# A change to a kernel

A Trainium2 kernel in raw Bass. Each change is traced through the code before it is run; then its result is given, and at the end why.

## The inputs

From the reference program:

~~~python
kernel_name = 'mk_vit_tower_d1_tok_img1024_r4_a1b711'
~~~

The reference program's inputs, by name, type and shape:

~~~text
x: float32 [16, 512, 256, 4]
L0_tok_weight: float32 [256, 4]
L0_tok_weighted_sum: float32 [256, 256]
L0_attn_wq: float32 [256, 1024]
L0_attn_wk: float32 [256, 1024]
L0_attn_wv: float32 [256, 1024]
L0_attn_wo: float32 [1024, 256]
L0_attn_proj: float32 [64, 64]
L0_attn_w1: float32 [256, 1024]
L0_attn_b1: float32 [1024]
L0_attn_w2: float32 [1024, 256]
L0_attn_b2: float32 [256]
L0_attn_g1: float32 [256]
L0_attn_beta1: float32 [256]
L0_attn_g2: float32 [256]
L0_attn_beta2: float32 [256]
L0_ffn_gate_w: float32 [9, 256]
L0_ffn_dyn_gate_w: float32 [8, 128, 256]
L0_ffn_dyn_up_w: float32 [8, 128, 256]
L0_ffn_dyn_down_w: float32 [8, 256, 128]
L0_ffn_sh_gate_w: float32 [1, 512, 256]
L0_ffn_sh_up_w: float32 [1, 512, 256]
L0_ffn_sh_down_w: float32 [1, 256, 512]
~~~

## The kernel

This version passes the check below. Parts that the changes do not touch are left out, as marked.

~~~python
import math
from contextlib import ExitStack
import concourse.bass as bass
from concourse import mybir
F32 = mybir.dt.float32
F16 = mybir.dt.float16
U32 = mybir.dt.uint32
ALU = mybir.AluOpType
ACT = mybir.ActivationFunctionType
AX = mybir.AxisListType
P = 128
T = 512
SEQS = 16
D = 256
# ... lines 15 to 20 left out
CH = 4
# ... lines 22 to 35 left out
TOK_SCALE = 256.0
V_SCALE = 64.0
WO_SCALE = 64.0
PHI_DOWN = 16.0
QK_SCALE = 1 / PHI_DOWN
def count(i, per, k):
    return i * per + k
# ... lines 43 to 53 left out
    gp.affine_select(out=mask, in_=mask, compare_op=ALU.is_ge, fill=0.0, base=0,
                     pattern=[[1, P]], channel_multiplier=-1).then_inc(made, 1)
# ... lines 56 to 58 left out
    gp.affine_select(out=ident, in_=ident, compare_op=ALU.not_equal, fill=1.0, base=0,
                     pattern=[[-1, P]], channel_multiplier=1).then_inc(made, 1)
def attention_phase(nc, io, w1_w, w2_w, mlp_loaded):
    with ExitStack() as ctx:
        def sb(name, shape, dt=F32):
            return ctx.enter_context(nc.sbuf_tensor(name, [P, *shape], dt))
        def sem(name):
            return ctx.enter_context(nc.semaphore(name))
# ... lines 67 to 71 left out
        ident = sb("ident", [P], F16)
        mask = sb("mask", [P])
# ... lines 74 to 79 stand in the diff
            ws = tmp("ws", [DT, D])
            wd = tmp("wd", [4, D])
            tok_w = tmp("tok_w", [2, D])
# ... lines 83 to 89 left out
            made = pre.enter_context(nc.semaphore("const_made"))
# ... lines 91 to 95 left out
            qk_hi = pre.enter_context(nc.semaphore("qk_hi"))
# ... lines 97 to 101 left out
            with nc.Block() as block:
# ... lines 103 to 116 left out
                def _(gp):
                    gp.memset(ones[:, :], 1.0 / D).then_inc(made, 1)
                    identity(nc, gp, ident[:, :], made, 1)
                    causal_mask(nc, gp, mask[:, :], made, 3)
                    gp.memset(block_mask[:, :, :, :], 0.0).then_inc(made, 1)
# ... lines 122 to 127 stand in the diff
                    for n in range(QK_GROUPS):
                        m, first = n % DT, n // DT * 4
# ... lines 130 to 136 left out
                def _(act):
                    act.dma_start(wqkT[:, 0:QT, :], io["wqT"].rearrange("(t p) n -> p t n", p=P)).then_inc(proj_loaded, 16)
                    act.dma_start(wqkT[:, QT:2 * QT, :], io["wkT"].rearrange("(t p) n -> p t n", p=P)).then_inc(proj_loaded, 16)
                    for k in range(XK):
# ... lines 141 to 143 left out
                        nc.scalar.activation(qk_h[:, k % DT, qk_cols(k)], ps[k % 2][:, :], ACT.Copy,
                                             scale=QK_SCALE).then_inc(qk_hi, 1)
# ... lines 146 to 194 left out
        on = sb("on", [2, 4, DH])
        oh, ol = sb("oh", [2, 4 * DH], F16), sb("ol", [2, 4 * DH], F16)
        ot = sb("ot", [2, QT, T], F16)
        at = sb("at", [DT, HALF])
# ... lines 199 to 352 left out
        def _(sp):
# ... lines 354 to 359 left out
            def rows(name, u):
                return io[name][u[0], :, :, u[1] * HALF:(u[1] + 1) * HALF].rearrange("t p n -> p t n")
            def store_rows(u):
                sp.wait_ge(h_ready, units(u, 1, 1))
                sp.dma_start(rows("h_dram", u), hT[:, :, :]).then_inc(h_stored, 16)
                sp.wait_ge(x0_ready, units(u, 1, 1))
                sp.dma_start(rows("x0_dram", u), x0[:, :, :]).then_inc(x0_stored, 16)
# ... lines 367 to 373 stand in the diff
                if not start:
                    store_attention(after(u, -1))
# ... lines 376 to 398 left out
            store_attention((SEQS - 1, 1))
            sp.wait_ge(h_stored, 16 * UNITS)
# ... lines 401 to 406 stand in the diff
                pe.matmul(out, wh, mh, start=first, stop=False, skip_group_check=True)
                pe.matmul(out, wl, mh, start=False, stop=False, skip_group_check=True)
                return pe.matmul(out, wh, ml, start=False, stop=last, skip_group_check=True)
            def half(u):
                return slice(u[1] * HALF, (u[1] + 1) * HALF)
            def mix(u, k):
# ... lines 413 to 416 left out
                for t in range(2):
                    for m in range(DT):
                        cols = slice(m * P, (m + 1) * P)
# ... lines 420 to 432 left out
            def bank_free(w, before):
                kind, n, back = before
# ... lines 435 to 549 left out
            def split(u, k):
                act.wait_ge(x_loaded[k], units(u, 16, 16))
                if some(units(u, XS, k + 1 - XS)):
                    act.wait_ge(tok_done, units(u, XS, k + 1 - XS))
                nc.scalar.activation(xh[:, k, :, :], xs[:, k, :, :], ACT.Copy).then_inc(xh_ready, 1)
# ... lines 555 to 609 left out
            def turn(i, c, g):
                act.wait_ge(turned, output_turn(i, c, g))
                if some(units((i, c // 2), 1, -1)):
                    act.wait_ge(at_done, units((i, c // 2), 1, -1))
                nc.scalar.activation(ot[:, :, 2 * g:2 * g + 2, c * P:(c + 1) * P],
                                     pT[:, 0:4 * P].rearrange("p (a f n) -> p a f n", a=2, f=2),
                                     ACT.Copy).then_inc(turn_read, 1)
# ... lines 617 to 755 left out
        def _(gp):
            gp.memset(vh[:, :, :, DH:VW], 1.0).then_inc(v_ones, 1)
            gp.memset(vl[:, :, :, DH:VW], 0.0).then_inc(v_ones, 1)
            def split(u, k):
                gp.wait_ge(xh_ready, units(u, XS, k + 1))
                if some(units(u, XS, k + 1 - XS)):
                    gp.wait_ge(tok_done, units(u, XS, k + 1 - XS))
                nc.gpsimd.tensor_tensor(xl[:, k, :, :], xs[:, k, :, :], xh[:, k, :, :], ALU.subtract).then_inc(xl_ready, 1)
# ... lines 764 to 779 left out
            def sums_split(i, c, g):
                u = 4 * c + g
                gp.wait_ge(kvh_ready, count(i, NKV, u + 1))
                pairs = slice(2 * g, 2 * g + 2)
# ... lines 784 to 788 left out
EXPERTS = 8
SLOTS = 1280
TILES = SLOTS // P
TOP = 4
ST = 4
TOKENS = SEQS * T
DUMMIES = P
W1_SCALE = 64.0
W2_SCALE = 64.0
GATE_SCALE = 8.0
# ... lines 799 to 804 stand in the diff
            return ctx.enter_context(nc.sbuf_tensor(name, [P, *shape], dt))
        def sem(name):
            return ctx.enter_context(nc.semaphore(name))
# ... lines 808 to 814 left out
        ident = sb("ident2", [P])
# ... lines 816 to 818 left out
        earlier = sb("earlier", [EXPERTS, EXPERTS])
        first_slot = sb("first_slot", [EXPERTS])
        rank_no = sb("rank_no", [TOP, EXPERTS])
        tid = sb("tid", [CH])
        carry = sb("carry", [EXPERTS])
# ... lines 824 to 830 stand in the diff
        def load_rows(sp, i):
            for dst, name, arrived in ((x0b, "x0_dram", x0_in), (atb, "at_dram", at_in), (hb_in, "h_dram", h_in)):
                sp.dma_start(dst[:, :, :], io[name][i].rearrange("t p n -> p t n")).then_inc(arrived, 16)
        with ExitStack() as pre:
            def tmp(name, shape, dt=F32):
# ... lines 836 to 842 stand in the diff
            hi_ready = pre.enter_context(nc.semaphore("w2_hi"))
            made = pre.enter_context(nc.semaphore("made2"))
            filled = pre.enter_context(nc.semaphore("filled"))
            cleared = pre.enter_context(nc.semaphore("cleared"))
            splits = [(w1_w, w1_h, w1_l, W1_SCALE), (w2_w, w2_h, w2_l, W2_SCALE), (sg_w, sg_h, sg_l, SH_SCALE),
                      (sd_w, sd_h, sd_l, SHD_SCALE), (gw_w, gw_h, gw_l, GATE_SCALE)]
            with nc.Block() as block:
                @block.sync
                def _(sp):
# ... lines 852 to 858 left out
                    sp.dma_start(b1m[:, :], io["b1"]).then_inc(loaded, 16)
# ... lines 860 to 867 stand in the diff
                    gp.memset(ones[:, :], 1.0 / D).then_inc(made, 1)
                    identity(nc, gp, ident[:, :], made, 1)
                    causal_mask(nc, gp, upto[:, :], made, 3)
                    gp.memset(earlier[:, :, :], 1.0).then_inc(made, 1)
                    gp.wait_ge(made, 6)
                    gp.affine_select(out=earlier[:, :, :], in_=earlier[:, :, :], compare_op=ALU.is_gt, fill=0.0,
                                     base=0, pattern=[[1, EXPERTS], [-1, EXPERTS]],
                                     channel_multiplier=0).then_inc(made, 1)
                    gp.iota(first_slot[:, :], [[SLOTS, EXPERTS]], base=0, channel_multiplier=0,
                            allow_small_or_imprecise_dtypes=True).then_inc(made, 1)
                    gp.iota(rank_no[:, :, :], [[1, TOP], [0, EXPERTS]], base=0, channel_multiplier=0,
# ... lines 879 to 898 stand in the diff
                                                       ALU.mult, ALU.subtract)
                @block.scalar
                def _(act):
                    for (w, h, l, scale), arrived, value in zip(splits, split_loaded, (32, 32, 32, 16, 16)):
                        act.wait_ge(arrived, value)
                        nc.scalar.activation(h[:, :, :], w[:, :, :], ACT.Copy, scale=scale).then_inc(hi_ready, 1)
# ... lines 905 to 908 left out
        gh, gl = sb("gh", [FT, T], F16), sb("gl", [FT, T], F16)
# ... lines 910 to 916 stand in the diff
        ob = sb("ob", [CH, D])
        lg = sb("lg", [CH, EXPERTS + 1])
        pair = [sb(f"pair{i}", [CH * EXPERTS, EXPERTS]) for i in range(5)]
        few = [sb(f"few{i}", [CH, EXPERTS]) for i in range(9)]
        one = [sb(f"one{i}", [CH]) for i in range(6)]
        ml9, e9 = sb("ml9", [CH, EXPERTS + 1]), sb("e9", [CH, EXPERTS + 1])
# ... lines 923 to 931 stand in the diff
        pY = [bank("pY0"), bank("pY1")]
        pA = [bank("pA0"), bank("pA1")]
        pL = bank("pL")
        (x1_ready, hb_ready, hx_ready, mean2_done, xc2_ready, sq2_ready, var2_done, rs2_step,
         tn2_ready, n2h_ready, n2l_ready) = [sem(n) for n in (
             "x1_ready", "hb_ready", "hx_ready", "mean2_done", "xc2_ready", "sq2_ready",
             "var2_done", "rs2_step", "tn2_ready", "n2h_ready", "n2l_ready")]
        (w1_done, gz_ready, gh_ready, gl_even, gl_odd, w2_done, hp_ready, mean3_done, xc3_ready, sq3_ready, var3_done,
# ... lines 940 to 951 stand in the diff
                s["w1"](i, before, (0, 1))
# ... lines 953 to 998 left out
        def at_start(i):
            return type(i) is int and i == 0
        block = ctx.enter_context(nc.Block())
        @block.sync
        def _(sp):
            def load(i):
# ... lines 1005 to 1038 stand in the diff
            def three(out, wh, wl, mh, ml, first, last):
                pe.matmul(out, wh, mh, start=first, stop=False, skip_group_check=True)
                pe.matmul(out, wl, mh, start=False, stop=False, skip_group_check=True)
                return pe.matmul(out, wh, ml, start=False, stop=last, skip_group_check=True)
            def mean2(i):
                pe.wait_ge(x1_ready, count(i, DT, DT))
                if not (type(i) is int and i < 2):
                    pe.wait_ge(ht_ready, count(i, 2, -2))
# ... lines 1047 to 1116 left out
            def down(i):
                pe.wait_ge(hp_ready, DT * SEQS if type(i) is int and i == SEQS - 1 else count(i + 1, DT, DT))
                for k in range(ST):
                    pe.wait_ge(ah_ready, count(i, ST, k + 1))
                    pe.wait_ge(al_ready, count(i, ST, k + 1))
                    for c in range(CH):
                        toks = slice(c * P, (c + 1) * P)
                        mm = three(pY[c % 2][:, c // 2 * D:(c // 2 + 1) * D], ah[:, k, toks], al[:, k, toks],
                                   sd_h[:, k, :], sd_l[:, k, :], k == 0 and c < 2, k == ST - 1)
                mm.then_inc(down_done, 1)
# ... lines 1127 to 1185 left out
        def _(act):
# ... lines 1187 to 1224 left out
            def gate_up(i, after, js):
                for j in js:
                    g = pW[0] if j % 2 == 0 else pA[0]
                    act.wait_ge(gu_done, count(i, 2 * ST, 2 * j + 1))
                    if j >= 2 or not at_start(i):
                        act.wait_ge(az_ready, count(i, ST, j - 1))
                    nc.scalar.activation(sz[:, j % 2, :], g[:, :], ACT.Silu, scale=1 / SH_SCALE).then_inc(sz_ready, 1)
# ... lines 1232 to 1239 left out
            def logits(i):
                act.wait_ge(lg_done, count(i, 1, 1))
                if not at_start(i):
                    act.wait_ge(routed, count(i, 1, 0))
                nc.scalar.activation(lg[:, :, :], pL[:, 0:CH * (EXPERTS + 1)].rearrange("p (c e) -> p c e", c=CH),
                                     ACT.Copy, scale=1 / GATE_SCALE).then_inc(lg_ready, 1)
                act.wait_ge(route, count(i, ROUTE_STEPS, EXP1_AFTER))
                nc.scalar.activation(few[1][:, :, :], few[0][:, :, :], ACT.Exp).then_inc(route_exp, 1)
# ... lines 1248 to 1256 stand in the diff
                for half in range(2):
                    act.wait_ge(ht_done, count(i, 2, half + 1))
                    if not at_start(i):
                        act.wait_ge(ob_ready, count(i, CH, 0))
                    nc.scalar.activation(ht[:, 2 * half:2 * half + 2, :],
                                         pA[half][:, :].rearrange("p (c n) -> p c n", c=2), ACT.Copy).then_inc(ht_ready, 1)
            def counts(i):
                exp_ln_tables(nc, act)
                act.wait_ge(route, count(i, ROUTE_STEPS, EXP2_AFTER))
                nc.scalar.activation(e9[:, :, :], ml9[:, :, :], ACT.Exp).then_inc(route_exp, 1)
            def nothing(i, *rest):
                pass
            run(act, dict(mean2=mean2, centre2=centre2, var2=var2, scale2=nothing, shift2=shift2, mask=nothing, w1=w1, w2=nothing, mean3=mean3, gate_up=gate_up, var3=nothing,
                          rstd3=rstd3, down=nothing, logits=logits, turn_rows=turn_rows, turn_sums=turn_sums,
# ... lines 1271 to 1276 stand in the diff
                    ve.wait_ge(tn2_ready, count(i, DT, 0))
# ... lines 1278 to 1347 left out
            def down(i):
                ve.wait_ge(routed, count(i, 1, 1))
                ve.wait_ge(ht_ready, count(i, 2, 2))
                if not at_start(i):
                    ve.wait_ge(ob_stored, count(i, 16, 0))
                ve.wait_ge(down_done, count(i, 1, 1))
                for c in range(CH):
                    nc.vector.scalar_tensor_tensor(ob[:, c, :], pY[c % 2][:, c // 2 * D:(c // 2 + 1) * D], w8[:, c:c + 1], ht[:, c, :],
                                                   ALU.mult, ALU.add).then_inc(ob_ready, 1)
            def flat(t):
                return t[:, :, :].rearrange("p c e -> p (c e)")
            def routing(i, lo, hi):
                E = EXPERTS
                state = [0]
                def link(make):
                    state[0] += 1
                    if lo < state[0] <= hi:
                        make().then_inc(route, 1)
                        ve.wait_ge(route, count(i, ROUTE_STEPS, state[0]))
# ... lines 1367 to 1436 left out
                wait(route_exp, 2, 2)
                link(lambda: V.tensor_reduce(zd[:, :], e9[:, :, 0:E], AX.X, ALU.add))
                link(lambda: V.tensor_tensor(z[:, :], zd[:, :], e9[:, :, E], ALU.add))
                link(lambda: V.reciprocal(zq[:, :], z[:, :]))
# ... lines 1441 to 1447 stand in the diff
                    return t[:, :, :].unsqueeze(2).broadcast_to([P, CH, TOP, E])
                link(lambda: V.tensor_tensor(by_rank, over_ranks(rank),
# ... lines 1450 to 1465 stand in the diff
                ve.wait_ge(lg_ready, count(i, 1, 1))
# ... lines 1467 to 1476 left out
        def _(gp):
            def rows(i):
                gp.wait_ge(x0_in, count(i, 16, 16))
                gp.wait_ge(at_in, count(i, 16, 16))
                if not at_start(i):
                    gp.wait_ge(xc2_ready, count(i, DT, 0))
                    gp.wait_ge(mean2_done, count(i, 1, 0))
                    gp.wait_ge(hx_ready, count(i, DT, 0))
                for m in range(DT):
                    nc.gpsimd.tensor_tensor(x1[:, m, :], x0b[:, m, :], atb[:, m, :], ALU.add).then_inc(x1_ready, 1)
# ... lines 1487 to 1499 left out
            def gate_up(i, after, js):
                for j in js:
                    gp.wait_ge(ah_ready, count(i, ST, j + 1))
                    nc.gpsimd.tensor_tensor(al[:, j, :], az[:, j % 2, :], ah[:, j, :], ALU.subtract).then_inc(al_ready, 1)
                    if after is None:
                        send(i, j, (0, 1))
            def rstd3(i):
# ... lines 1507 to 1509 left out
                if not (type(i) is int and i >= SEQS - 2):
# ... lines 1511 to 1523 stand in the diff
                if type(i) is int and i == SEQS - 1:
# ... lines 1525 to 1531 left out
            def down(i):
# ... lines 1533 to 1546 left out
            def mean2(i):
                if type(i) is int and i < 2:
# ... lines 1549 to 1566 stand in the diff
            return ctx.enter_context(nc.sbuf_tensor(name, [P, *shape], dt))
        def sem(name):
            return ctx.enter_context(nc.semaphore(name))
        def bank(name):
            return ctx.enter_context(nc.psum_tensor(name, [P, 512], F32))
# ... lines 1572 to 1581 stand in the diff
        yb = sb("yb", [4, D])
# ... lines 1583 to 1807 stand in the diff
        mlp_loaded = ctx.enter_context(nc.semaphore("mlp_loaded"))
# ... lines 1809 to 1811 left out
def kernel(**inputs):
# ... lines 1813 to 1849 left out
    io, launch = {}, {}
    for name, v in arrays.items():
        launch[f"in_{name}"] = v
        io[name] = nc.dram_tensor(f"in_{name}", list(v.shape), mybir.dt.from_np(v.dtype), kind="ExternalInput").ap()
    io["out"] = nc.dram_tensor("out_rows", [TOKENS + DUMMIES, D], F32, kind="ExternalOutput").ap()
    for name in ("h_dram", "x0_dram", "at_dram"):
        io[name] = nc.dram_tensor(name, [SEQS, DT, P, T], F32, kind="Internal").ap()
    io["xrow_dram"] = nc.dram_tensor("xrow_dram", [TOKENS + DUMMIES, 2 * D], F16, kind="Internal").ap()
    io["list_dram"] = nc.dram_tensor("list_dram", [EXPERTS * SLOTS, 2], U32, kind="Internal").ap()
# ... lines 1859 to 1861 left out
~~~

## The check

Each version is built for the chip and then run in the instruction-level simulator with its race detector on. The run must end, and the outputs must be finite and agree with the reference within bounds. A version can fail by a data race, a semaphore race, a deadlock, NaN or inf, wrong values, a read of memory that it has not written, or a refusal by the build. The simulator fills memory that was never written with NaN and refuses most reads of bytes that still belong to an earlier tile.

## Change 1, to the kernel above

~~~diff
--- before.py
+++ after.py
@@ -74,6 +74,8 @@
         block_mask = sb("block_mask", [2, 2, VW])
         g1 = sb("g1", [DT])
         b1 = sb("b1", [DT])
+        blank = sb("blank", [ROW], U32)
+        slots_cleared = sem("slots_cleared")
         with ExitStack() as pre:
             def tmp(name, shape, dt=F32):
                 return pre.enter_context(nc.sbuf_tensor(name, [P, *shape], dt))
@@ -122,6 +124,10 @@
                     gp.wait_ge(made, 6)
                     gp.memset(block_mask[0:DH, :, 0, :], 1.0).then_inc(made, 1)
                     gp.memset(block_mask[DH:P, :, 1, :], 1.0).then_inc(made, 1)
+                    gp.wait_ge(made, 8)
+                    gp.memset(blank[:, :], 0).then_inc(made, 1)
+                    gp.wait_ge(made, 9)
+                    gp.iota(blank[:, ROW_ID:ROW_ID + 1], [[0, 1]], base=TOKENS, channel_multiplier=1)
                 @block.tensor
                 def _(pe):
                     pe.wait_ge(proj_loaded, 64)
@@ -367,7 +373,12 @@
             def store_attention(u):
                 sp.wait_ge(at_ready, units(u, 1, 1))
                 sp.dma_start(rows("at_dram", u), at[:, :, :]).then_inc(at_stored, 16)
+            def clear_slots(e):
+                rows = io["slot_dram"][e * SLOTS:(e + 1) * SLOTS, :].rearrange("(p n) w -> p n w", p=P)
+                sp.dma_start(rows, blank[:, :].unsqueeze(1).broadcast_to([P, TILES, ROW])).then_inc(slots_cleared, 16)
             def unit(u, start=False, load_more=True, mix=True):
+                if u[1] == 1 and u[0] < EXPERTS:
+                    clear_slots(u[0])
                 if load_more:
                     load(after(u, 3), 0)
                     load(after(u, 3), 1)
@@ -401,6 +412,7 @@
             sp.wait_ge(x0_stored, 16 * UNITS)
             sp.wait_ge(at_stored, 16 * UNITS)
             sp.wait_ge(mlp_loaded, 32)
+            sp.wait_ge(slots_cleared, 16 * EXPERTS)
         @block.tensor
         def _(pe):
             def three(out, wh, wl, mh, ml, first, last):
@@ -799,6 +811,9 @@
 SH_SCALE = 16.0
 SHD_SCALE = 16.0
 FAR = 1.0e6
+ROW_ID = D
+ROW_W = D + 1
+ROW = 272
 def mlp_phase(nc, io, w1_w, w2_w, mlp_loaded):
     with ExitStack() as ctx:
         def sb(name, shape, dt=F32):
@@ -824,7 +839,6 @@
         vecs = sb("vecs", [4, DT])
         b1m = sb("b1m", [FT])
         mb2 = vecs[:, 2, :]
-        empty = sb("empty", [EXPERTS * SLOTS // P, 2], U32)
         zrow = sb("zrow", [D])
         x0b, hb_in, atb = sb("x0b", [DT, T]), sb("hb_in", [DT, T]), sb("atb", [DT, T])
         x0_in, h_in, at_in = sem("x0_in"), sem("h_in"), sem("at_in")
@@ -836,7 +850,6 @@
                 return pre.enter_context(nc.sbuf_tensor(name, [P, *shape], dt))
             sg_w, sd_w = tmp("sg_w", [DT, 2 * ST * P]), tmp("sd_w", [ST, D])
             gw_w = tmp("gw_w", [DT, EXPERTS + 1])
-            dummy_id = tmp("dummy_id", [1])
             loaded = pre.enter_context(nc.semaphore("w2_loaded"))
             split_loaded = [mlp_loaded, mlp_loaded, *(pre.enter_context(nc.semaphore(n)) for n in (
                 "sg_loaded", "sd_loaded", "gw_loaded"))]
@@ -860,8 +873,7 @@
                     load_rows(sp, 0)
                     sp.wait_ge(filled, 1)
                     sp.dma_start(io["out"][TOKENS:TOKENS + DUMMIES, :], zrow[:, :]).then_inc(cleared, 16)
-                    sp.dma_start(io["xrow_dram"][TOKENS:TOKENS + DUMMIES, :], zrow[:, :].bitcast(F16)).then_inc(cleared, 16)
-                    sp.wait_ge(cleared, 32)
+                    sp.wait_ge(cleared, 16)
                     sp.wait_ge(loaded, 64)
                 @block.gpsimd
                 def _(gp):
@@ -879,20 +891,15 @@
                             allow_small_or_imprecise_dtypes=True).then_inc(made, 1)
                     gp.iota(tid[:, :], [[P, CH]], base=0, channel_multiplier=1,
                             allow_small_or_imprecise_dtypes=True).then_inc(made, 1)
-                    gp.iota(dummy_id[:, :], [[0, 1]], base=TOKENS, channel_multiplier=1,
-                            allow_small_or_imprecise_dtypes=True).then_inc(made, 1)
                 @block.vector
                 def _(ve):
                     ve.memset(carry[:, :], 0.0)
                     ve.memset(ones16[:, :], 1.0)
                     ve.memset(zrow[:, :], 0.0).then_inc(filled, 1)
-                    ve.memset(empty[:, :, :], 0).then_inc(filled, 1)
-                    ve.wait_ge(made, 11)
-                    ve.wait_ge(filled, 2)
+                    ve.wait_ge(made, 10)
+                    ve.wait_ge(filled, 1)
                     nc.vector.tensor_copy(ident16[:, :], ident[:, :])
                     nc.vector.tensor_copy(upto16[:, :], upto[:, :]).then_inc(filled, 1)
-                    nc.vector.tensor_copy(empty[:, :, 0],
-                                          dummy_id[:, :].broadcast_to([P, EXPERTS * SLOTS // P])).then_inc(filled, 1)
                     for n, (w, h, l, scale) in enumerate(splits):
                         ve.wait_ge(hi_ready, n + 1)
                         nc.vector.scalar_tensor_tensor(l[:, :, :], w[:, :, :], scale, h[:, :, :],
@@ -910,7 +917,7 @@
         hp = sb("hp", [DT, T])
         xc3, sq3, ln3, rs3, xn = sb("xc3", [DT, T]), sb("sq3", [DT, T]), sb("ln3", [T]), sb("rs3", [T]), sb("xn", [DT, T])
         xnh, xnl = sb("xnh", [DT, T], F16), sb("xnl", [DT, T], F16)
-        xt = sb("xt", [CH, 2 * D], F16)
+        xt = sb("xt", [2, CH, ROW], U32)
         ht = sb("ht", [CH, D])
         sz, az = sb("sz", [2, T]), sb("az", [2, T])
         ah, al = sb("ah", [ST, T], F16), sb("al", [ST, T], F16)
@@ -923,9 +930,8 @@
         rw, m0, rank = sb("rw", [CH, EXPERTS]), sb("m0", [CH, EXPERTS]), sb("rank", [CH, EXPERTS])
         m16 = sb("m16", [CH, EXPERTS], F16)
         w8 = sb("w8", [CH])
-        slot_f, w_f = sb("slot_f", [CH, TOP]), sb("w_f", [CH, TOP])
+        slot_f, far = sb("slot_f", [CH, TOP]), sb("far", [CH, TOP])
         slot_u = sb("slot_u", [CH, TOP], U32)
-        entry = sb("entry", [CH, TOP, 2], U32)
         def bank(name):
             return ctx.enter_context(nc.psum_tensor(name, [P, 512], F32))
         pW = [bank("pW0"), bank("pW1")]
@@ -940,12 +946,12 @@
          rs3_step, xn_ready, xnh_ready, xnl_ready) = [sem(n) for n in (
              "w1_done", "gz_ready", "gh_ready", "gl_even", "gl_odd", "w2_done", "hp_ready", "mean3_done", "xc3_ready",
              "sq3_ready", "var3_done", "rs3_step", "xn_ready", "xnh_ready", "xnl_ready")]
-        (lg_done, lg_ready, xt_done, xt_ready, xt_stored, ht_done, ht_ready, gu_done, sz_ready, az_ready, ah_ready,
+        (lg_done, lg_ready, xt_done, xt_ready, ht_done, ht_ready, gu_done, sz_ready, az_ready, ah_ready,
          al_ready, down_done, ob_ready, ob_stored) = [sem(n) for n in (
-             "lg_done", "lg_ready", "xt_done", "xt_ready", "xt_stored", "ht_done", "ht_ready", "gu_done", "sz_ready",
+             "lg_done", "lg_ready", "xt_done", "xt_ready", "ht_done", "ht_ready", "gu_done", "sz_ready",
              "az_ready", "ah_ready", "al_ready", "down_done", "ob_ready", "ob_stored")]
-        (route, route_exp, mask_ready, cum_done, cum_read, routed, list_ready, list_sent, lists_cleared) = [sem(n) for n in (
-            "route", "route_exp", "mask_ready", "cum_done", "cum_read", "routed", "list_ready", "list_sent", "lists_cleared")]
+        (route, route_exp, mask_ready, cum_done, cum_read, routed, rows_sent, pads_zeroed) = [sem(n) for n in (
+            "route", "route_exp", "mask_ready", "cum_done", "cum_read", "routed", "rows_sent", "pads_zeroed")]
         passed = sem("passed2")
         def run(engine, s):
             def body(i, before, after):
@@ -1005,34 +1011,20 @@
                 sp.wait_ge(x1_ready, count(i, DT, 0))
                 sp.wait_ge(hb_ready, count(i, DT, 0))
                 load_rows(sp, i)
-            def store_rows(i):
-                for half in range(2):
-                    sp.wait_ge(xt_ready, count(i, 2, half + 1))
-                    rows = io["xrow_dram"][0:TOKENS, :].rearrange("(s c p) n -> s p c n", c=CH, p=P)
-                    sp.dma_start(rows[i, :, 2 * half:2 * half + 2, :],
-                                 xt[:, 2 * half:2 * half + 2, :]).then_inc(xt_stored, 16)
             def store_out(i):
                 rows = io["out"][0:TOKENS, :].rearrange("(s c p) n -> s p c n", c=CH, p=P)
                 sp.wait_ge(ob_ready, count(i, CH, CH))
                 sp.dma_start(rows[i], ob[:, :, :]).then_inc(ob_stored, 16)
-            sp.dma_start(io["list_dram"].rearrange("(e p n) w -> p e n w", p=P, n=TILES),
-                         empty[:, :, :].rearrange("p (e n) w -> p e n w", n=TILES)).then_inc(lists_cleared, 16)
             load(1)
             load(2)
-            store_rows(0)
             load(3)
             store_out(0)
-            store_rows(1)
             for i in range(2, SEQS - 2):
                 load(i + 2)
                 store_out(i - 1)
-                store_rows(i)
             store_out(SEQS - 3)
-            store_rows(SEQS - 2)
             store_out(SEQS - 2)
-            store_rows(SEQS - 1)
             store_out(SEQS - 1)
-            sp.wait_ge(xt_stored, 32 * SEQS)
             sp.wait_ge(ob_stored, 16 * SEQS)
         @block.tensor
         def _(pe):
@@ -1248,9 +1240,9 @@
             def turn_rows(i, before):
                 for half in range(2):
                     act.wait_ge(xt_done, count(i, 2, half + 1))
-                    if not at_start(i):
-                        act.wait_ge(xt_stored, count(i, 32, 0))
-                    nc.scalar.activation(xt[:, 2 * half:2 * half + 2, :],
+                    if i >= 2:
+                        act.wait_ge(rows_sent, count(i - 1, 16 * CH * TOP, 0))
+                    nc.scalar.activation(xt[:, i % 2, 2 * half:2 * half + 2, 0:ROW_ID].bitcast(F16),
                                          pA[half][:, :].bitcast(F16).rearrange("p (c n) -> p c n", c=2),
                                          ACT.Copy).then_inc(xt_ready, 1)
             def turn_sums(i):
@@ -1271,6 +1263,7 @@
                           counts=counts))
         @block.vector
         def _(ve):
+            ve.memset(xt[:, :, :, ROW_W + EXPERTS:ROW], 0).then_inc(pads_zeroed, 1)
             def centre2(i):
                 ve.wait_ge(mean2_done, count(i, 1, 1))
                 if not at_start(i):
@@ -1441,7 +1434,11 @@
                 link(lambda: V.scalar_tensor_tensor(w8[:, :], e9[:, :, E], 1 / SHD_SCALE, zq[:, :], ALU.mult, ALU.mult))
                 link(lambda: V.tensor_tensor(s1[:, :], zd[:, :], zq[:, :], ALU.mult))
                 link(lambda: V.tensor_tensor(gd[:, :, :], rw[:, :, :], per_chunk(s1), ALU.mult))
-                link(lambda: V.tensor_tensor(gd[:, :, :], gd[:, :, :], mf[:, :, :], ALU.mult))
+                if lo <= state[0] < hi and i >= 2:
+                    ve.wait_ge(rows_sent, count(i - 1, 16 * CH * TOP, 0))
+                link(lambda: V.scalar_tensor_tensor(xt[:, i % 2, :, ROW_W:ROW_W + E].bitcast(F32), gd[:, :, :],
+                                                    1 / DYN_SCALE, mf[:, :, :], ALU.mult, ALU.mult))
+                link(lambda: V.tensor_copy(xt[:, i % 2, :, ROW_ID], tid[:, :]))
                 by_rank = a[:, 0:CH * TOP, :].rearrange("p (c k) e -> p c k e", c=CH)
                 picked = b[:, 0:CH * TOP, :].rearrange("p (c k) e -> p c k e", c=CH)
                 def over_ranks(t):
@@ -1450,16 +1447,12 @@
                                              rank_no[:, :, :].unsqueeze(1).broadcast_to([P, CH, TOP, E]), ALU.is_equal))
                 link(lambda: V.tensor_tensor(picked, by_rank, over_ranks(t1), ALU.mult))
                 link(lambda: V.tensor_reduce(flat(slot_f), b[:, 0:CH * TOP, :], AX.X, ALU.add))
-                link(lambda: V.tensor_tensor(picked, by_rank, over_ranks(gd), ALU.mult))
-                if lo <= state[0] < hi and not at_start(i):
-                    ve.wait_ge(list_sent, count(i, 16 * CH * TOP, 0))
-                link(lambda: V.tensor_reduce(w_f[:, :, :].rearrange("p c k -> p (c k)"), b[:, 0:CH * TOP, :], AX.X, ALU.add))
-                link(lambda: V.tensor_copy(entry[:, :, :, 1].bitcast(F32), w_f[:, :, :]))
-                link(lambda: V.tensor_copy(entry[:, :, :, 0], tid[:, :].unsqueeze(2).broadcast_to([P, CH, TOP])))
                 link(lambda: V.tensor_scalar(tid[:, :], tid[:, :], float(T), None, ALU.add))
-                link(lambda: V.tensor_scalar(w_f[:, :, :], slot_f[:, :, :], 0.0, FAR, ALU.is_equal, ALU.mult))
+                link(lambda: V.tensor_scalar(far[:, :, :], slot_f[:, :, :], 0.0, FAR, ALU.is_equal, ALU.mult))
                 if hi == ROUTE_STEPS:
-                    V.scalar_tensor_tensor(slot_u[:, :, :], slot_f[:, :, :], -1.0, w_f[:, :, :],
+                    if i >= 1:
+                        ve.wait_ge(rows_sent, count(i, 16 * CH * TOP, 0))
+                    V.scalar_tensor_tensor(slot_u[:, :, :], slot_f[:, :, :], -1.0, far[:, :, :],
                                            ALU.add, ALU.add).then_inc(routed, 1)
                 assert state[0] == ROUTE_STEPS, state
             def logits(i):
@@ -1511,13 +1504,14 @@
                     rows(i + 2)
             def send(i, c, ranks):
                 if c == ranks[0] == 0:
-                    gp.wait_ge(lists_cleared, 16)
+                    gp.wait_ge(pads_zeroed, 1)
+                    gp.wait_ge(xt_ready, count(i, 2, 2))
                     gp.wait_ge(routed, count(i, 1, 1))
                     gp.sem_inc(passed, 1)
                 for k in ranks:
                     nc.gpsimd.indirect_dma_start(
-                        io["list_dram"], bass.IndirectOffsetOnAxis(slot_u[:, c, k:k + 1], 0), entry[:, c, k, :],
-                        None, bounds_check=EXPERTS * SLOTS - 1, oob_is_err=False).then_inc(list_sent, 16)
+                        io["slot_dram"], bass.IndirectOffsetOnAxis(slot_u[:, c, k:k + 1], 0), xt[:, i % 2, c, :],
+                        None, bounds_check=EXPERTS * SLOTS - 1, oob_is_err=False).then_inc(rows_sent, 16)
             def nothing(i, *rest):
                 pass
             def mean3(i, before):
@@ -1549,18 +1543,18 @@
                     rows(i)
             run(gp, dict(mean2=mean2, centre2=nothing, var2=var2, scale2=nothing, shift2=nothing, mask=nothing, w1=w1, w2=w2, mean3=mean3, gate_up=gate_up, var3=nothing,
                          rstd3=rstd3, down=down, logits=nothing, turn_rows=nothing, turn_sums=nothing, counts=counts))
-            gp.wait_ge(list_sent, 16 * CH * TOP * SEQS)
-ROUTE_STEPS = 54
+            gp.wait_ge(rows_sent, 16 * CH * TOP * SEQS)
+ROUTE_STEPS = 51
 EXP1_AFTER = 2
 MASK_AFTER = 28
 EXP2_AFTER = 36
-ROUTE_CUTS = (43, 47, 51, ROUTE_STEPS)
+ROUTE_CUTS = (43, 46, 49, ROUTE_STEPS)
 DYN_SCALE = 8.0
 WCOLS = 2 * DT * P + D
 GROUPS = TILES // 2
 PG = 2 * GROUPS
 PT = 2 * TILES
-RING = 10
+RING = 6
 def routed_phase(nc, io):
     with ExitStack() as ctx:
         def sb(name, shape, dt=F32):
@@ -1572,10 +1566,7 @@
         ident = sb("ident3", [P], F16)
         wf = sb("wf", [2, WCOLS])
         wh, wl = sb("wh", [2, WCOLS], F16), sb("wl", [2, WCOLS], F16)
-        gid = sb("gid", [TILES * 2, 2], U32)
-        sid = sb("sid", [TILES * 2, 2], U32)
-        lw = sb("lw", [TILES * 2])
-        xg = sb("xg", [RING, 2 * D], F16)
+        xg = sb("xg", [RING, 2, ROW], U32)
         xf = sb("xf", [2, 2 * DT, 2 * P], F16)
         sz, az = sb("sz3", [2, 2 * P]), sb("az3", [2, 2 * P])
         ah, al = sb("ah3", [2, 2 * P], F16), sb("al3", [2, 2 * P], F16)
@@ -1583,225 +1574,169 @@
         pT = [bank("pT3a"), bank("pT3b")]
         pG = [bank("pG3a"), bank("pG3b")]
         pD = [bank("pD3a"), bank("pD3b")]
-        made, gid_in, sid_in, lw_ready = sem("made3"), sem("gid_in"), sem("sid_in"), sem("lw_ready")
+        made = sem("made3")
         w_in = [sem("w_in0"), sem("w_in1")]
         wh_ready, wl_ready = sem("wh_ready"), sem("wl_ready")
-        gathered = [sem(f"gathered{n}") for n in range(RING)]
+        rows_in = [sem(f"rows_in{n}") for n in range(RING)]
         t_done, xf_ready, gu_done = sem("t_done"), sem("xf_ready"), sem("gu_done3")
         sz_ready, az_ready, ah_ready, al_ready = sem("sz_ready3"), sem("az_ready3"), sem("ah_ready3"), sem("al_ready3")
         d_done, y_ready = sem("d_done"), sem("y_ready")
         added = [sem(f"added{n}") for n in range(4)]
         passed = sem("passed")
-        PAIRS = EXPERTS // 2
-        lists = io["list_dram"].rearrange("(e two p n) w -> e p two n w", two=2, p=P, n=TILES)
-        def at_start(i):
-            return type(i) is int and i == 0
-        def run(engine, body):
-            body(0, True)
-            for i in range(1, PAIRS - 1):
-                body(i, True)
-            body(PAIRS - 1, False)
+        ALL = EXPERTS * GROUPS
+        def landed(engine, n):
+            engine.wait_ge(added[n % 4], 16 * (n // 4 + 1))
         block = ctx.enter_context(nc.Block())
         @block.sync
         def _(sp):
-            def gather_list(i):
-                if not at_start(i):
-                    for n in range(RING):
-                        sp.wait_ge(gathered[n], count(i, 32, 0))
-                sp.dma_start(gid[:, :, :].rearrange("p (two n) w -> p two n w", two=2), lists[i]).then_inc(gid_in, 16)
-            def scatter_list(i):
-                if not at_start(i):
-                    for n in range(4):
-                        sp.wait_ge(added[n], count(i, 80, 0))
-                    sp.wait_ge(lw_ready, count(i, 1, 0))
-                sp.dma_start(sid[:, :, :].rearrange("p (two n) w -> p two n w", two=2), lists[i]).then_inc(sid_in, 16)
-            def weights(i, s):
-                if not at_start(i):
-                    sp.wait_ge(wl_ready, count(i, 2, s - 1))
-                pairs = io["dyn_w"].rearrange("(e two) p n -> e two p n", two=2)
-                sp.dma_start(wf[:, s, :], pairs[i, s]).then_inc(w_in[s], 16)
-            def body(i, more):
-                if more:
-                    weights(i + 1, 0)
-                    gather_list(i + 1)
-                    weights(i + 1, 1)
-                    scatter_list(i + 1)
-            gather_list(0)
-            weights(0, 0)
-            weights(0, 1)
-            scatter_list(0)
-            run(sp, body)
+            def rows(g):
+                e, part = g // GROUPS, g % GROUPS
+                if g >= RING:
+                    landed(sp, 2 * (g - RING))
+                    landed(sp, 2 * (g - RING) + 1)
+                table = io["slot_dram"][e * SLOTS:(e + 1) * SLOTS, :].rearrange("(p n) w -> p n w", p=P)
+                sp.dma_start(xg[:, g % RING, :, :], table[:, 2 * part:2 * part + 2, :]).then_inc(rows_in[g % RING], 16)
+            def weights(e):
+                if e >= 2:
+                    sp.wait_ge(wl_ready, e - 1)
+                sp.dma_start(wf[:, e % 2, :], io["dyn_w"][e]).then_inc(w_in[e % 2], 16)
+            rows(0)
+            weights(0)
+            rows(1)
+            weights(1)
+            for g in range(2, RING):
+                rows(g)
+            for g in range(RING, ALL):
+                if g % GROUPS == 2 and g // GROUPS + 1 < EXPERTS:
+                    weights(g // GROUPS + 1)
+                rows(g)
         @block.tensor
         def _(pe):
             def three(out, wh_, wl_, mh, ml, first, last):
                 pe.matmul(out, wh_, mh, start=first, stop=False, skip_group_check=True)
                 pe.matmul(out, wl_, mh, start=False, stop=False, skip_group_check=True)
                 return pe.matmul(out, wh_, ml, start=False, stop=last, skip_group_check=True)
-            def turn(i, g):
-                if g >= 2 or not at_start(i):
-                    pe.wait_ge(xf_ready, count(i, PG, g - 1))
+            def turn(g):
+                pe.wait_ge(rows_in[g % RING], 16 * (g // RING + 1))
+                if g >= 2:
+                    pe.wait_ge(xf_ready, g - 1)
                 out = pT[g % 2][:, :].bitcast(F16)
                 for b in range(2):
-                    slot = (2 * g + b) % RING
-                    pe.wait_ge(gathered[slot], count(i, 32, 16 * ((2 * g + b) // RING + 1)))
                     for w in range(2 * DT):
                         at = w * 2 * P + b * P
-                        mm = pe.transpose(out[:, at:at + P], xg[:, slot, w * P:(w + 1) * P], ident[:, :])
+                        src = xg[:, g % RING, b, w * P // 2:(w + 1) * P // 2].bitcast(F16)
+                        mm = pe.transpose(out[:, at:at + P], src, ident[:, :])
                 mm.then_inc(t_done, 1)
-            def gate_up(i, g):
+            def gate_up(g):
                 e = g // GROUPS
                 if g % GROUPS == 0:
-                    pe.wait_ge(wh_ready, count(i, 2, e + 1))
-                    pe.wait_ge(wl_ready, count(i, 2, e + 1))
-                pe.wait_ge(xf_ready, count(i, PG, g + 1))
-                if g >= 2 or not at_start(i):
-                    pe.wait_ge(az_ready, count(i, PG, g - 1))
+                    pe.wait_ge(wh_ready, e + 1)
+                    pe.wait_ge(wl_ready, e + 1)
+                pe.wait_ge(xf_ready, g + 1)
+                if g >= 2:
+                    pe.wait_ge(az_ready, g - 1)
                 for half in range(2):
                     for t in range(DT):
                         at = (half * DT + t) * P
-                        mm = three(pG[g % 2][:, half * 2 * P:(half + 1) * 2 * P], wh[:, e, at:at + P], wl[:, e, at:at + P],
+                        mm = three(pG[g % 2][:, half * 2 * P:(half + 1) * 2 * P], wh[:, e % 2, at:at + P], wl[:, e % 2, at:at + P],
                                    xf[:, g % 2, t, :], xf[:, g % 2, DT + t, :], half == 0 and t == 0, t == DT - 1)
                 mm.then_inc(gu_done, 1)
-            def down(i, g):
+            def down(g):
                 e = g // GROUPS
-                pe.wait_ge(ah_ready, count(i, PG, g + 1))
-                pe.wait_ge(al_ready, count(i, PG, g + 1))
-                if g >= 2 or not at_start(i):
-                    pe.wait_ge(y_ready, count(i, PT, 2 * (g - 1)))
+                pe.wait_ge(ah_ready, g + 1)
+                pe.wait_ge(al_ready, g + 1)
+                if g >= 2:
+                    pe.wait_ge(y_ready, 2 * (g - 1))
                 cols = slice(2 * DT * P, WCOLS)
                 for b in range(2):
                     toks = slice(b * P, (b + 1) * P)
                     mm = three(pD[g % 2][:, b * D:(b + 1) * D], ah[:, g % 2, toks], al[:, g % 2, toks],
-                               wh[:, e, cols], wl[:, e, cols], b == 0, True)
+                               wh[:, e % 2, cols], wl[:, e % 2, cols], b == 0, True)
                 mm.then_inc(d_done, 1)
-            def body(i, more):
-                turn(i, 0)
-                for g in range(PG):
-                    if g + 1 < PG:
-                        turn(i, g + 1)
-                    gate_up(i, g)
-                    if g > 0:
-                        down(i, g - 1)
-                down(i, PG - 1)
             pe.wait_ge(made, 2)
-            run(pe, body)
+            turn(0)
+            for g in range(ALL):
+                if g + 1 < ALL:
+                    turn(g + 1)
+                gate_up(g)
+                if g > 0:
+                    down(g - 1)
+            down(ALL - 1)
         @block.scalar
         def _(act):
-            def split(i, e):
-                act.wait_ge(w_in[e], count(i, 16, 16))
-                if not at_start(i):
-                    act.wait_ge(d_done, count(i, PG, (e - 1) * GROUPS))
-                nc.scalar.activation(wh[:, e, :], wf[:, e, :], ACT.Copy, scale=DYN_SCALE).then_inc(wh_ready, 1)
-            def silu(i, g):
-                act.wait_ge(gu_done, count(i, PG, g + 1))
-                if g >= 2 or not at_start(i):
-                    act.wait_ge(az_ready, count(i, PG, g - 1))
+            def split(e):
+                act.wait_ge(w_in[e % 2], 16 * (e // 2 + 1))
+                if e >= 2:
+                    act.wait_ge(d_done, (e - 1) * GROUPS)
+                nc.scalar.activation(wh[:, e % 2, :], wf[:, e % 2, :], ACT.Copy, scale=DYN_SCALE).then_inc(wh_ready, 1)
+            def silu(g):
+                act.wait_ge(gu_done, g + 1)
+                if g >= 2:
+                    act.wait_ge(az_ready, g - 1)
                 nc.scalar.activation(sz[:, g % 2, :], pG[g % 2][:, 0:2 * P], ACT.Silu,
                                      scale=1 / DYN_SCALE).then_inc(sz_ready, 1)
-            def weigh(i, g):
-                act.wait_ge(d_done, count(i, PG, g + 1))
-                if g == 0:
-                    act.wait_ge(lw_ready, count(i, 1, 1))
+            def weigh(g):
+                act.wait_ge(d_done, g + 1)
                 for b in range(2):
-                    n = 2 * g + b
-                    if n >= 4 or not at_start(i):
-                        act.wait_ge(added[n % 4], count(i, 80, 16 * (n // 4)))
+                    n, w = 2 * g + b, ROW_W + g // GROUPS
+                    if n >= 4:
+                        landed(act, n - 4)
                     nc.scalar.activation(yb[:, n % 4, :], pD[g % 2][:, b * D:(b + 1) * D], ACT.Copy,
-                                         scale=lw[:, n:n + 1]).then_inc(y_ready, 1)
-            def body(i, more):
-                for g in range(PG):
-                    if g == 1:
-                        split(i, 1)
-                    if g == GROUPS + 1 and more:
-                        split(i + 1, 0)
-                    silu(i, g)
-                    if g > 0:
-                        weigh(i, g - 1)
-                weigh(i, PG - 1)
-            split(0, 0)
-            run(act, body)
+                                         scale=xg[:, g % RING, b, w:w + 1].bitcast(F32)).then_inc(y_ready, 1)
+            split(0)
+            for g in range(ALL):
+                if g % GROUPS == 1 and g // GROUPS + 1 < EXPERTS:
+                    split(g // GROUPS + 1)
+                silu(g)
+                if g > 0:
+                    weigh(g - 1)
+            weigh(ALL - 1)
         @block.vector
         def _(ve):
-            def split(i, e):
-                ve.wait_ge(wh_ready, count(i, 2, e + 1))
-                nc.vector.scalar_tensor_tensor(wl[:, e, :], wf[:, e, :], DYN_SCALE, wh[:, e, :],
+            def split(e):
+                ve.wait_ge(wh_ready, e + 1)
+                nc.vector.scalar_tensor_tensor(wl[:, e % 2, :], wf[:, e % 2, :], DYN_SCALE, wh[:, e % 2, :],
                                                ALU.mult, ALU.subtract).then_inc(wl_ready, 1)
-            def weights_of_list(i):
-                ve.wait_ge(sid_in, count(i, 16, 16))
-                if not at_start(i):
-                    ve.wait_ge(y_ready, count(i, PT, 0))
-                nc.vector.tensor_scalar(lw[:, :], sid[:, :, 1].bitcast(F32), 1 / DYN_SCALE, None,
-                                        ALU.mult).then_inc(lw_ready, 1)
-            def features(i, g):
-                ve.wait_ge(t_done, count(i, PG, g + 1))
-                if g >= 2 or not at_start(i):
-                    ve.wait_ge(gu_done, count(i, PG, g - 1))
+            def features(g):
+                ve.wait_ge(t_done, g + 1)
+                if g >= 2:
+                    ve.wait_ge(gu_done, g - 1)
                 nc.vector.tensor_copy(xf[:, g % 2, :, :], pT[g % 2][:, :].bitcast(F16).rearrange(
                     "p (w n) -> p w n", n=2 * P)).then_inc(xf_ready, 1)
-            def hidden(i, g):
+            def hidden(g):
                 s = g % 2
-                ve.wait_ge(sz_ready, count(i, PG, g + 1))
+                ve.wait_ge(sz_ready, g + 1)
                 nc.vector.scalar_tensor_tensor(az[:, s, :], pG[s][:, 2 * P:], 1 / DYN_SCALE, sz[:, s, :],
                                                ALU.mult, ALU.mult).then_inc(az_ready, 1)
-                ve.wait_ge(az_ready, count(i, PG, g + 1))
-                if g >= 2 or not at_start(i):
-                    ve.wait_ge(d_done, count(i, PG, g - 1))
+                ve.wait_ge(az_ready, g + 1)
+                if g >= 2:
+                    ve.wait_ge(d_done, g - 1)
                 nc.vector.tensor_copy(ah[:, s, :], az[:, s, :]).then_inc(ah_ready, 1)
-                ve.wait_ge(ah_ready, count(i, PG, g + 1))
+                ve.wait_ge(ah_ready, g + 1)
                 nc.vector.tensor_tensor(al[:, s, :], az[:, s, :], ah[:, s, :], ALU.subtract).then_inc(al_ready, 1)
-            def body(i, more):
-                features(i, 0)
-                weights_of_list(i)
-                for g in range(PG):
-                    if g + 1 < PG:
-                        features(i, g + 1)
-                    if g == 1:
-                        split(i, 1)
-                    if g == GROUPS + 1 and more:
-                        split(i + 1, 0)
-                    hidden(i, g)
-            split(0, 0)
-            run(ve, body)
+            split(0)
+            features(0)
+            for g in range(ALL):
+                if g + 1 < ALL:
+                    features(g + 1)
+                if g % GROUPS == 1 and g // GROUPS + 1 < EXPERTS:
+                    split(g // GROUPS + 1)
+                hidden(g)
         @block.gpsimd
         def _(gp):
             identity(nc, gp, ident[:, :], made, 0)
-            def gather(i, n):
-                if n == 0:
-                    gp.wait_ge(gid_in, count(i, 16, 16))
-                if n >= RING or not at_start(i):
-                    gp.wait_ge(t_done, count(i, PG, (n - RING) // 2 + 1))
+            for n in range(2 * ALL):
+                gp.wait_ge(y_ready, n + 1)
+                if n % TILES == 0 and n > 0:
+                    for m in range(n - 4, n):
+                        landed(gp, m)
                 gp.sem_inc(passed, 1)
-                nc.gpsimd.indirect_dma_start(xg[:, n % RING, :], None, io["xrow_dram"],
-                                             bass.IndirectOffsetOnAxis(gid[:, n, 0:1], 0)).then_inc(gathered[n % RING], 16)
-            def add(i, g):
-                for b in range(2):
-                    n = 2 * g + b
-                    gp.wait_ge(y_ready, count(i, PT, n + 1))
-                    if n % TILES == 0 and (n > 0 or not at_start(i)):
-                        for s in range(4):
-                            done = len([m for m in range(n) if m % 4 == s])
-                            gp.wait_ge(added[s], count(i, 80, 16 * done))
-                    gp.sem_inc(passed, 1)
-                    nc.gpsimd.indirect_dma_start(io["out"], bass.IndirectOffsetOnAxis(sid[:, n, 0:1], 0),
-                                                 yb[:, n % 4, :], None, compute_op=ALU.add,
-                                                 ).then_inc(added[n % 4], 16)
-            def body(i, more):
-                for g in range(PG):
-                    for b in range(2):
-                        n = 2 * g + b + RING
-                        if n < PT:
-                            gather(i, n)
-                        elif more:
-                            gather(i + 1, n - PT)
-                    if g > 0:
-                        add(i, g - 1)
-                add(i, PG - 1)
-            for n in range(RING):
-                gather(0, n)
-            run(gp, body)
-            for n in range(4):
-                gp.wait_ge(added[n], 80 * PAIRS)
+                nc.gpsimd.indirect_dma_start(io["out"], bass.IndirectOffsetOnAxis(xg[:, n // 2 % RING, n % 2, ROW_ID:ROW_ID + 1], 0),
+                                             yb[:, n % 4, :], None, compute_op=ALU.add).then_inc(added[n % 4], 16)
+            for n in range(2 * ALL - 4, 2 * ALL):
+                landed(gp, n)
 def build(nc, io):
+    io["slot_dram"] = nc.dram_tensor("slot_dram", [EXPERTS * SLOTS, ROW], U32, kind="Internal").ap()
     with ExitStack() as ctx:
         w1_w = ctx.enter_context(nc.sbuf_tensor("w1_w", [P, DT, FT * P], F32))
         w2_w = ctx.enter_context(nc.sbuf_tensor("w2_w", [P, FT, D], F32))
~~~

### Trace

1. Inventory, in diff order.
- Attention constants: `blank` [272] U32 (1088 B), semaphore `slots_cleared`. The gpsimd setup adds a memset and an iota on `blank`.
- Attention sync: `clear_slots(e)`, called in `unit` when `u[1] == 1 and u[0] < EXPERTS`, with a final wait for 128.
- Constants: `ROW_ID`=256, `ROW_W`=257, `ROW`=272.
- MLP setup: `empty`, `dummy_id` and the `xrow_dram` clear go. `cleared` target is 16, `made` target 10, `filled` target 1.
- MLP buffers: `xt` becomes [2, CH, ROW] U32. `entry` and `w_f` go, `far` comes. `store_rows` and the list clear go.
- Semaphores: `xt_stored`, `list_sent`, `list_ready` and `lists_cleared` are replaced by `rows_sent` and `pads_zeroed`.
- `turn_rows`, routing links, `send`: ids and weights go into `xt`, and whole rows are scattered to `slot_dram`. `ROUTE_STEPS` is 51.
- Routed phase: contiguous loads into `xg` [6,2,272], a flat loop of 40 groups, and index and scale taken from `xg`.
- `build`: declares `slot_dram` [10240, 272].

2. `blank`. Counts on `made`: ones 1, identity 3, causal mask 5, block_mask memset 6, two partial memsets 8, blank memset 9. `gp.wait_ge(made, 9)` orders the iota after the memset. Is the uncounted iota seen by the DMA? It is the last gpsimd instruction of a setup Block, and its reader is in the next Block. The order rests on the Block's end. The Trainium skill does not say what a Block's end drains, so a little doubt stays. The iota writes U32 8192+p, without overflow.

3. Clears. `clear_slots(0)` covers rows 0..1279 as p×10 from a broadcast source. A DMA source may repeat. For e=7 it covers rows 8960..10239. Eight increments of 16 give 128, and the wait asks for the total, so which one lands first does not matter. `slot_dram` is complete before the attention phase ends. Whether every (e,1) passes through `unit` is in lines left out.

4. MLP setup counts. `made`: ones 1, identity 3, mask 5, earlier 6, affine 7, first_slot 8, rank_no 9, tid 10, which matches the wait. `filled` reaches 1 at zrow and is awaited as 1. `cleared` has one DMA, 16. No printed wait still asks for a removed increment.

5. Link count. The `gd` mask product stays one link and the id copy adds one. Four links go (picked×gd, reduce, two entry copies). 54+1-4=51, so the assert holds. The cuts 43, 46, 49, 51 rise, and every link waits for itself. `lo <= state[0] < hi` puts the wait in the segment that runs the next link. `tid` is copied to `ROW_ID` before the `+ T` link, so the id is that of sequence i.

6. Row contents. Words 0..255 are ACT's 512 fp16 values, word 256 the id, 257..264 the weights, 265..271 the pad memset. All 272 words have a writer. The weight is gd·mf/8. Formerly `lw` supplied the 1/DYN_SCALE, and that is gone, so the scale is applied once. An expert e row reads word `ROW_W + g // GROUPS`, the weight of that same expert. Bitcasting contiguous inner runs of even bytes keeps the alignment: 1088 is a multiple of 4.

7. Does `send` see everything? It waits `pads_zeroed`, `xt_ready` 2i+2 and `routed` i+1. ACT's two halves, the pads and Vector's words (each link waited on `route` before `routed`) are covered.

8. Reuse of `xt` and `slot_u`. A sequence has 16 sends × 16 = 256. For i=2, `count(1, 256, 0)`=256 means sequence 0 has been sent; for i=15, 3584. Could sends of sequence i-1 fill the count early? They are issued after `routed` of i-1, and that write waited `rows_sent` ≥ 256(i-1). So the count is unambiguous, which the DMA page's warning on shared semaphores requires. `slot_u` for i waits 256i, all its readers. The final wait is 4096.

9. New cycle? Vector's wait for 256i used to stand before the `w_f` reduce and now stands later, so it blocks less. The wait at the weights link is already met by the previous sequence's `slot_u` wait. ACT's wait looks back two sequences. The new gpsimd wait on `xt_ready` needs `turn_rows(i)` before anything on ACT that depends on gpsimd after send(i). The order in `run` is left out, so this cannot be closed by a line. The former `store_rows(i)` stood before `store_out(i)` on sync, which agrees with an early `turn_rows`.

10. Routed loads. g=0..5 fill six slots with no wait. g=6 waits landed(0) and landed(1): `added[0]`≥16, `added[1]`≥16. g=39 uses slot 3 and waits adds 66 and 67: `added[2]`, `added[3]` ≥272. An add landing implies that its index read, the ACT scale read and the PE transposes of that group are over, through `y_ready`, `d_done` and `t_done`. Add n+4 needs yb refilled, and ACT does that after landed(n), so `added` is unambiguous too.

11. Readers of `xg`. PE waits `rows_in[g % RING]` at 16(g//6+1); each slot's next load follows the previous landing. ACT's scale follows `d_done` g+1, and gpsimd's index follows `y_ready` n+1, both behind PE's wait. Transpose source w·64..(w+1)·64 U32 is 128 fp16, as before. The output is 1024 fp16, one bank; 2-byte pairs are aligned.

12. Weights. Sync issues 0 and 1, then 2 at g=7, 3 at g=12, up to 7 at g=32. `weights(2)` waits `wl_ready` 1. `split(2)` on ACT at g=6 waits `w_in[0]` 32 and `d_done` 5. Sync must first pass rows(6), which needs adds 0 and 1, and ACT has weighed up to group 4 by then. `d_done` 5 was awaited by weigh(4) in loop 5. `split(7)` at g=31 waits load 7, issued after rows(31), which needs group 25. No cycle. Vector's split is behind `wh_ready`, hence behind the downs of expert e-2.

13. PE/ACT/Vector rotation at g=0, 20, 39: `pT` by `xf_ready` g-1, `pG` by `az_ready` g-1, `pD` by `y_ready` 2(g-1), `xf` by `gu_done` g-1, `ah`/`al` by `d_done` g-1. At the end down(39), weigh(39), adds 78 and 79, and four final landings.

14. Accumulates. Within an expert real ids are unique. Dummy ids 8192+p repeat across tiles, with values 0·0, so a lost addition changes nothing. Between experts, n%10==0 waits the last four adds; older ones landed before their `yb` slot was rewritten. Empty slots are all zero, so silu gives 0 and no NaN.

15. Space. `xt` grows by 4608 B against 640+128 B removed; `xg` grows by 2816 B with 400 B removed. The totals cannot be formed.

16. Weighing. No fault was found. The riskiest new access is `send` reading `xt` with three writers; `gp.wait_ge(xt_ready, count(i, 2, 2))`, `pads_zeroed` and `routed` close it, and `rows_sent` guards its reuse. What remains is unseen phase order and space in the MLP phase. The forecast is a pass.

Verdict before the run: it passes the check (chance of passing: 82 in 100).

### Result

The version passed the check. It also gave the right result on a Trainium2 chip.

## Why change 1 passed

A near version failed with a data race:

~~~text
RaceCondition: Serialization hazard (Pool instruction with Q7 core 0 writing SBUF partitions 64-79 then Pool instruction with Q7 core 4 writing SBUF partitions 64-79): the earlier instruction is Pool instruction #13 and engine Pool is only synchronized with Pool instructions through #11 when the current instruction issues; two Q7 cores both reading, or both writing, the same 16 SBUF partitions at the same time can corrupt data and hang the Pool engine (seen on trn2 hardware). Make the Pool engine wait for the earlier instruction's completion before it issues the current one.
Earlier instruction:
[cut]
~~~

From that version to this one:

~~~diff
--- before.py
+++ after.py
@@ -125,4 +125,5 @@
                     gp.memset(block_mask[0:DH, :, 0, :], 1.0).then_inc(made, 1)
                     gp.memset(block_mask[DH:P, :, 1, :], 1.0).then_inc(made, 1)
+                    gp.wait_ge(made, 8)
                     gp.memset(blank[:, :], 0).then_inc(made, 1)
                     gp.wait_ge(made, 9)
~~~

The easiest place to break is the new gpsimd setup code. `gp.memset(block_mask[DH:P, :, 1, :], 1.0)` starts at partition DH, and the next instruction, `gp.memset(blank[:, :], 0)`, starts at partition 0. Settled fact: in a Pool compute instruction the Q7 cores are counted from the operand's start partition. The message names core 0 and core 4 both writing partitions 64-79, which fits a start at 64 for the former and at 0 for the latter. The two write different buffers, yet the same 16 partitions, so no data dependency shows the hazard.

`gp.wait_ge(made, 8)` closes it. The count before it is ones 1, identity 3, causal mask 5, block_mask 6, partial memsets 7 and 8, so 8 means that both partial memsets are complete. `gp.wait_ge(made, 9)` then separates the blank memset from the iota on the same bytes.

The near version lacks only that wait, and Pool was synchronized through #11 while #13 was pending; #13 is likely the memset at `DH:P`. The rule comes from the message. The GPSIMD page supports part of it: consecutive Pool instructions are no barrier between cores.

In the MLP phase, `send` waits `pads_zeroed`, `xt_ready` and `routed`, which cover the three writers of `xt`.

The trace in hindsight. The forecast was right, but the trace did not close the risk that the near version shows. Step 2 counts `made` to 8 and 9 correctly, yet tests only the iota after the memset; it never asks what `gp.wait_ge(made, 8)` protects, and step 16 names `send` as the riskiest access. Recounts hold: 51 links, 256 per sequence, 4096 in all, 272 for adds 66 and 67. Steps 3, 9 and 16 rested on left-out lines; step 2 left the Block's end open. For the simulator the pass settles the phase order, the space and the uncounted iota in this program; the right result on the chip is one run and proves no ordering rule.

To carry over. When a Pool compute instruction is added beside one whose operand starts at another partition, check that a wait on the earlier one's completion stands between them, even when the buffers differ, because different Q7 cores may serve the same 16 partitions.
